# A change to a kernel

A Trainium2 kernel in raw Bass. Each change is traced through the code before it is run; then its result is given, and at the end why.

## The inputs

From the reference program:

~~~python
kernel_name = 'mk_seq_preln_d2_jaxref_r8_32ae03'
~~~

The reference program's inputs, by name, type and shape:

~~~text
L0_attn_x: float32 [8, 256, 256]
L0_attn_W: float32 [256, 256]
L0_attn_g1: float32 [16]
L0_attn_g2: float32 [16]
L0_attn_g3: float32 [16]
L0_ffn_gate_w: float32 [4, 256]
L0_ffn_w1: float32 [4, 512, 256]
L0_ffn_w3: float32 [4, 512, 256]
L0_ffn_w2: float32 [4, 256, 512]
L0_ffn_sw1: float32 [256, 256]
L0_ffn_sw3: float32 [256, 256]
L0_ffn_sw2: float32 [256, 256]
L1_attn_Wk: float32 [256, 256]
L1_attn_Wv: float32 [256, 256]
L1_attn_Wr: float32 [256, 256]
L1_attn_Wo: float32 [256, 256]
L1_attn_tm_k: float32 [1, 1, 256]
L1_attn_tm_v: float32 [1, 1, 256]
L1_attn_tm_r: float32 [1, 1, 256]
L1_attn_time_decay: float32 [256]
L1_attn_time_first: float32 [256]
L1_attn_ln_g: float32 [256]
L1_attn_ln_b: float32 [256]
L1_ffn_gate_w: float32 [8, 256]
L1_ffn_gate_b: float32 [8]
L1_ffn_w1: float32 [8, 512, 256]
L1_ffn_b1: float32 [8, 512]
L1_ffn_w2: float32 [8, 256, 256]
L1_ffn_b2: float32 [8, 256]
~~~

## The kernel

This version passes the check below. Parts that the changes do not touch are left out, as marked.

~~~python
from contextlib import ExitStack, contextmanager
import numpy as np
import concourse.bass as bass
from concourse import mybir
ALU = mybir.AluOpType
ACT = mybir.ActivationFunctionType
F32 = mybir.dt.float32
F32R = mybir.dt.float32r
AX_X = mybir.AxisListType.X
P = 128
B, T, D = 8, 256, 256
TOK = B * T
NT = TOK // P
KB = D // P
S = T // P
NH, DH = 16, 16
NP = NH // 2
LN_EPS = 1e-5
RMS_EPS = 1.1920928955078125e-07
def f32(ap):
    return ap.bitcast(F32)
def at_least(eng, semaphore, value):
    if not (isinstance(value, int) and value <= 0):
        eng.wait_ge(semaphore, value)
def upto(value, most):
    return min(value, most) if isinstance(value, int) else value
def split_product(pe, out, lhs, rhs, k_blocks):
    steps = [(a, c, k) for k in range(k_blocks) for a, c in ((0, 0), (0, 1), (1, 0))]
    for n, (a, c, k) in enumerate(steps):
        last = pe.matmul(out, lhs(a, k), rhs(c, k), start=(n == 0), stop=(n == len(steps) - 1))
    return last
def aggregate(dve, m, aggr_done):
    for t in range(NT):
        last = dve.bn_aggr(m.mv[:, t, :], m.bn6[:, t, :])
# ... lines 35 to 40 left out
    sb = lambda name, shape, dt=F32: ctx.enter_context(nc.sbuf_tensor(name, shape, dt))
    m.x_res = sb("x_res", [P, NT, D])
    m.ident = sb("ident", [P, P])
    m.bn6 = sb("bn6", [P, NT, 6])
    m.mv = sb("mv", [P, NT, 2])
    m.var_eps = sb("var_eps", [P, NT])
    m.rstd = sb("rstd", [P, NT])
# ... lines 48 to 56 left out
    m.banks = ctx.enter_context(nc.psum_tensor("banks", [P, 8, 512], F32))
# ... lines 58 to 64 left out
    x_here, id_zero, id_ready, half_ready, bn_done, aggr_done, eps_done, rstd_done = (
        nc.alloc_semaphore(n) for n in
        ("x_here", "id_zero", "id_ready", "half_ready", "bn_done", "aggr_done", "eps_done", "rstd_done"))
# ... lines 68 to 71 left out
        for half in range(2):
# ... lines 73 to 98 left out
        for name, to in (("count_up", m.count_up), ("group_starts", m.group_starts), ("token", m.token),
                         ("neg_row", m.neg_row), ("f0", m.expert_less["f0"]), ("f1", m.expert_less["f1"])):
# ... lines 101 to 115 left out
    sb = lambda name, shape, dt=F32: ctx.enter_context(nc.sbuf_tensor(f"a_{name}", shape, dt))
    sem = lambda name: nc.alloc_semaphore(f"a_{name}")
    w_stage, wt = sb("w_stage", [P, KB, D]), sb("wt", [P, KB, D])
# ... lines 119 to 125 left out
    sixteenth, mean_of = sb("sixteenth", [P, 8]), sb("mean_of", [P, 8])
    xn = sb("xn", [P, S, D])
    xt, wt_x, sq = sb("xt", [P, KB, T]), sb("wt_x", [P, KB, T]), sb("sq", [P, KB, T])
    ms_eps, rr, rr_wide = sb("ms_eps", [P, S * NH]), sb("rr", [P, S * NH]), sb("rr_wide", [P, S * NH, DH])
    ut, qt = sb("ut", [P, 2, KB, T]), sb("qt", [P, 2, 2, KB, T])
    vv, vs = sb("vv", [P, 2, S * NH, 2, DH]), sb("vs", [P, 2, S * NH, 2, DH])
# ... lines 132 to 141 left out
     eps_done, rstd_done, row_done, mean_done, w_ready) = (
# ... lines 143 to 150 left out
    scores = m.banks[:, 4:8, :].rearrange("p i (s t) -> p i s t", s=S)
    by_head = lambda tile, z: tile[:, z].rearrange("p (s k i e) r d -> p k e s i r d", s=S, k=KB, i=QH)
    def schedule(w):
        for step in (w.norm, w.turn_x, w.copy_x, w.heads, w.copy_w, w.mean_sq, w.root):
            step(0)
        for step in (w.norm, w.turn_x, w.copy_x, w.heads):
            step(1)
        for step in (w.spread, w.scale_u, w.make_q):
# ... lines 159 to 161 left out
        for step in (w.turn_u, w.take_v):
            step(0)
        for step in (w.copy_w, w.mean_sq, w.root):
# ... lines 165 to 212 left out
        last = NQ * B - 1
        for step in (w.take_out, w.rows, w.collect):
            step(last)
        for step in (w.turn_y, w.copy_y, w.project, w.add):
# ... lines 217 to 227 left out
        def norm(self, b): pass
# ... lines 229 to 234 left out
        def spread(self, b): pass
# ... lines 236 to 243 left out
        def ratio(self, n): pass
# ... lines 245 to 250 left out
        def project(self, b): pass
        def add(self, b): pass
# ... lines 253 to 286 left out
            def spread(self, b):
                pe.wait_ge(rr_ready, b + 1)
                at_least(pe, v_ready, b)
                at_least(pe, x1_done, b - 2)
                for k in range(KB):
                    for s in range(S):
                        at = s * NH + k * NH // KB
                        last = pe.matmul(own[:, k * T + s * P:k * T + (s + 1) * P],
                                         rr_wide[:, at:at + NH // KB, :].rearrange("p h d -> p (h d)"),
                                         m.ident[:], start=True, stop=True)
                last.then_inc(rr_in, 1)
# ... lines 298 to 355 left out
            def project(self, b):
                pe.wait_ge(yt_ready, b + 1)
                for s in range(S):
                    for k in range(KB):
                        last = pe.matmul(own[:, s * D:(s + 1) * D], yt[:, k, s * P:(s + 1) * P], w_g3[:, k, :],
                                         start=(k == 0), stop=(k == KB - 1))
                last.then_inc(proj_in, 1)
# ... lines 363 to 427 left out
            def norm(self, b):
                at_least(dve, xt_in, b)
                for s in range(S):
                    t = S * b + s
                    last = dve.tensor_scalar(xn[:, s, :], m.x_res[:, t, :], m.mv[:, t, 0:1],
                                             m.rstd[:, t:t + 1], ALU.subtract, ALU.mult)
                last.then_inc(xn_ready, 1)
# ... lines 435 to 490 left out
            def add(self, b):
                dve.wait_ge(proj_in, b + 1)
                two = m.x_res[:, S * b:S * b + S, :]
                dve.tensor_tensor(two, two, own.rearrange("p (s c) -> p s c", s=S), ALU.add).then_inc(x1_done, 1)
                dve.wait_ge(x1_done, b + 1)
                for t in range(S * b, S * b + S):
                    last = dve.bn_stats(m.bn6[:, t, :], m.x_res[:, t, :])
                last.then_inc(bn_done, 1)
        steps = [0]
        def then(ins):
            steps[0] += 1
            ins.then_inc(prep, 1)
            dve.wait_ge(prep, steps[0])
# ... lines 504 to 516 left out
        then(dve.scalar_tensor_tensor(out=gq_of[:, 1:2], in0=odd_f[:], scalar=1.0 / DH, in1=gq_col[:],
                                      op0=ALU.mult, op1=ALU.mult))
# ... lines 519 to 529 left out
        class Pool(Work):
            def root(self, b):
                pool.wait_ge(ms_ready, b + 1)
                pool.tensor_tensor(rr[:], ms_eps[:], m.neg_half[:, 0:S * NH], ALU.pow).then_inc(rr_found, 1)
                pool.wait_ge(rr_found, b + 1)
                at_least(pool, rr_in, b)
                pool.tensor_copy(rr_wide[:], rr[:].unsqueeze(2).broadcast_to([P, S * NH, DH])).then_inc(rr_ready, 1)
# ... lines 537 to 560 left out
    sb = lambda name, shape, dt=F32: ctx.enter_context(nc.sbuf_tensor(f"{v.tag}_{name}", shape, dt))
# ... lines 562 to 576 left out
def router_phase(nc, m, A, v, k, ctx):
    E, HS = v.experts, 256
    HSB = HS // P
    sb = lambda name, shape, dt=F32: ctx.enter_context(nc.sbuf_tensor(f"{v.tag}r_{name}", shape, dt))
    sem = lambda name: nc.alloc_semaphore(f"{v.tag}r_{name}")
    xn = sb("xn", [P, 2, S, D])
    xt_hi, xt_lo = sb("xt_hi", [P, 2, KB, S * P], F32R), sb("xt_lo", [P, 2, KB, S * P], F32R)
# ... lines 584 to 593 left out
        th, s1, h = (sb(n, [P, 2, HSB * S * P]) for n in ("th", "s1", "h"))
# ... lines 595 to 598 left out
     th_done, s1_done, h_done, hh_done, hl_done, down_done, added, hi_done, lo_done, gate_done, bias_done) = (
# ... lines 600 to 614 left out
        def slot(c, z, half):
            at = c if isinstance(c, int) else 1
            if v.shared and at > 0:
                w.second_h(c - 1, 1 - z)
            if at < C - 2:
                w.norm(c + 2, z, half + 1)
            if at < C - 1:
                w.turn(c + 1, 1 - z)
            w.products(c, z)
            if v.shared and at > 0:
                w.down(c - 1, 1 - z)
            w.weights(c, z, half)
# ... lines 627 to 640 left out
        def norm(self, c, z, half): pass
        def turn(self, c, z): pass
        def products(self, c, z): pass
# ... lines 644 to 659 left out
            def norm(self, c, z, half):
                sp.wait_ge(xn_ready, c + 1)
                sp.dma_start(k.xn_dram[0:TOK].rearrange("(c s p) d -> c p s d", s=S, p=P)[bass.ds(c, 1)].rearrange("c p s d -> p (c s) d"),
                             xn[:, z]).then_inc(stored[z], 16)
# ... lines 664 to 687 left out
            def turn(self, c, z):
                pe.wait_ge(xn_ready, c + 1)
                at_least(pe, xth, c)
                at_least(pe, xtl, c)
                for kb in range(KB):
                    for s in range(S):
                        last = pe.transpose(m.banks[:, 0, (kb * S + s) * P:(kb * S + s + 1) * P],
                                            xn[:, z, s, kb * P:(kb + 1) * P], m.ident[:])
                last.then_inc(xt_in_psum, 1)
# ... lines 697 to 731 left out
    def _(act):
        class Act(Work):
            def turn(self, c, z):
                act.wait_ge(xt_in_psum, c + 1)
                at_least(act, up_done, c - 1)
                act.activation(xt_hi[:, z].rearrange("p k t -> p (k t)"), m.banks[:, 0, :], ACT.Copy).then_inc(xth, 1)
            def products(self, c, z):
                if v.shared:
                    act.wait_ge(up_done, c + 1)
                    at_least(act, s1_done, c - 1)
                    act.activation(th[:, z], m.banks[:, 2 + 2 * z, :], ACT.Tanh, scale=v.slope / 2).then_inc(th_done, 1)
# ... lines 743 to 759 left out
    def _(dve):
        class Dve(Work):
            def norm(self, c, z, half):
                at_least(dve, xt_in_psum, c - 1)
                if not (isinstance(c, int) and c < 2):
                    dve.wait_ge(stored[z], 16 * half)
                for s in range(S):
                    at = bass.ds(S * c + s, 1)
                    last = dve.tensor_scalar(xn[:, z, s:s + 1, :], m.x_res[:, at, :], m.mv[:, at, 0],
                                             m.rstd[:, at], ALU.subtract, ALU.mult)
                last.then_inc(xn_ready, 1)
            def turn(self, c, z):
                dve.wait_ge(xth, c + 1)
                at_least(dve, up_done, c - 1)
                dve.tensor_tensor(xt_lo[:, z].rearrange("p k t -> p (k t)"), m.banks[:, 0, :],
                                  f32(xt_hi[:, z]).rearrange("p k t -> p (k t)"), ALU.subtract).then_inc(xtl, 1)
            def products(self, c, z):
# ... lines 777 to 779 left out
                if v.lin_bias:
                    ins = dve.tensor_tensor(out, lg, gate_b[:].unsqueeze(2).broadcast_to([P, E, S]), ALU.add)
                else:
                    ins = dve.tensor_copy(out, lg)
# ... lines 784 to 798 left out
            def down(self, c, z):
                dve.wait_ge(down_done, c + 1)
                two = m.x_res[:, bass.ds(S * c, S), :]
# ... lines 802 to 813 left out
        if v.lin_bias:
            flat = lambda t: t[0:2].rearrange("p e n -> p (e n)")
# ... lines 816 to 829 left out
def rank_phase(nc, m, v, k, ctx):
    E, NTL = v.experts, v.tiles
    I32, F16 = mybir.dt.int32, mybir.dt.float16
    sb = lambda name, shape, dt=F32: ctx.enter_context(nc.sbuf_tensor(f"{v.tag}k_{name}", shape, dt))
# ... lines 834 to 836 left out
    lg2, both, ex, diff, ex2 = (sb("lg2", [P, E, NT]), sb("both", [P, E, NT]), sb("ex", [P, E, NT]),
                                sb("diff", [P, NT]), sb("ex2", [P, NT]))
    total = sb("total", [P, NT])
    count, before, zeros = sb("count", [P, E, NT]), sb("before", [P, E, NT]), sb("zeros", [P, E * NT])
# ... lines 841 to 850 left out
    step, scalar_step, picks, ranked, rows_ready, listed, zeros_ready, tiles_known, first_plane = (
# ... lines 852 to 868 left out
    def _(pe):
        pe.wait_ge(ranked, 1)
        flat = both[:].rearrange("p e t -> p (e t)")
# ... lines 872 to 885 left out
    def _(dve):
        done = [0]
        def then(ins):
            done[0] += 1
            ins.then_inc(step, 1)
            dve.wait_ge(step, done[0])
# ... lines 892 to 916 left out
        flat = lambda t: t[:].rearrange("p e t -> p (e t)")
# ... lines 918 to 925 left out
        then(dve.scalar_tensor_tensor(out=base[:], in0=base[:], scalar=float(P), in1=before[:, :, 0],
                                      op0=ALU.mult, op1=ALU.subtract))
# ... lines 928 to 962 left out
def expert_phase(nc, m, v, k, ctx):
    HB, NTL, HID = v.hb, v.tiles, v.hidden
    GB, YB = 6, 4
    sb = lambda name, shape, dt=F32: ctx.enter_context(nc.sbuf_tensor(f"{v.tag}x_{name}", shape, dt))
    sem = lambda name: nc.alloc_semaphore(f"{v.tag}x_{name}")
    xg = sb("xg", [P, GB, D])
    xt_hi, xt_lo = sb("xt_hi", [P, 2, KB * P], F32R), sb("xt_lo", [P, 2, KB * P], F32R)
    th, s1, h = (sb(n, [P, 2, HID]) for n in ("th", "s1", "h"))
    ht_hi, ht_lo = sb("ht_hi", [P, 2, HID], F32R), sb("ht_lo", [P, 2, HID], F32R)
    yout = sb("yout", [P, YB, D])
    (xt_in_psum, xth, xtl, up_done, th_done, s1_done, h_done, ht_in_psum, hth, htl, down_done, y_done) = (
        sem(n) for n in
        "xt_in_psum xth xtl up_done th_done s1_done h_done ht_in_psum hth htl down_done y_done".split())
# ... lines 976 to 984 left out
    def schedule(w):
# ... lines 986 to 1025 left out
    def _(pe):
        class PE:
# ... lines 1028 to 1034 left out
            def up(self, t):
# ... lines 1036 to 1040 left out
                xt = (xt_hi, xt_lo)
# ... lines 1042 to 1095 left out
    def _(dve):
        class Dve:
# ... lines 1098 to 1110 left out
            def turn_h(self, t):
                dve.wait_ge(hth, t + 1)
                at_least(dve, down_done, t - 1)
                dve.scalar_tensor_tensor(out=ht_lo[:, t % 2, :], in0=h_turned, scalar=0.5, in1=f32(ht_hi[:, t % 2, :]),
                                         op0=ALU.mult, op1=ALU.subtract).then_inc(htl, 1)
            def down(self, t): pass
        schedule(Dve())
def gather_phase(nc, m, v, k, out, ctx):
    GB = 4
    sb = lambda name, shape, dt=F32: ctx.enter_context(nc.sbuf_tensor(f"{v.tag}c_{name}", shape, dt))
# ... lines 1121 to 1135 left out
    def _(dve):
        for t in range(NT):
            z, x_t = t % GB, m.x_res[:, t, :]
            for c in range(2):
                dve.wait_ge(gathered[z][c], 16 * (t // GB + 1))
                ins = dve.scalar_tensor_tensor(out=x_t, in0=y[:, z, c, :], scalar=k.weight[:, c, t:t + 1], in1=x_t,
                                               op0=ALU.mult, op1=ALU.add)
                if c == 0:
                    ins.then_inc(one_added, 1)
                    dve.wait_ge(one_added, t + 1)
                else:
                    ins.then_inc(both_added, 1)
    @block.sync
    def _(sp):
        for t in range(NT):
            sp.wait_ge(both_added, t + 1)
            sp.dma_start(out.rearrange("(t p) d -> p t d", p=P)[:, t, :], m.x_res[:, t, :]).then_inc(stored, 16)
        sp.wait_ge(stored, 16 * NT)
def planes_phase(nc, m, v, k, ctx):
    sb = lambda name, shape, dt=F32: ctx.enter_context(nc.sbuf_tensor(f"{v.tag}c_{name}", shape, dt))
    sem = lambda name: nc.alloc_semaphore(f"{v.tag}c_{name}")
    y = sb("y", [P, 2, NT, D])
    here = [[sem(f"here{c}{b}") for b in range(B)] for c in range(2)]
    weighed = [sem(f"weighed{c}") for c in range(2)]
    first_added, added, bn_done, aggr_done, eps_done, rstd_done = (
        sem(n) for n in "first_added added bn_done aggr_done eps_done rstd_done".split())
# ... lines 1162 to 1164 left out
    def _(act):
        for b in range(B):
            act.dma_start(y[:, 1, S * b:S * b + S, :], rows(k.y_dram[TOK:2 * TOK], b)).then_inc(here[1][b], 16)
        for b in range(B):
            for c in range(2):
                act.wait_ge(here[c][b], 16)
                for t in range(S * b, S * b + S):
                    last = act.activation(y[:, c, t, :], y[:, c, t, :], ACT.Copy, scale=k.weight[:, c, t:t + 1])
                last.then_inc(weighed[c], 1)
    @block.gpsimd
    def _(pool):
        for b in range(B):
            two = slice(S * b, S * b + S)
            pool.wait_ge(weighed[0], b + 1)
            pool.tensor_tensor(m.x_res[:, two, :], m.x_res[:, two, :], y[:, 0, two, :], ALU.add).then_inc(first_added, 1)
        pool.wait_ge(eps_done, 1)
        pool.tensor_tensor(m.rstd[:], m.var_eps[:], m.neg_half[:, 0:NT], ALU.pow).then_inc(rstd_done, 1)
    @block.vector
    def _(dve):
        for b in range(B):
            two = slice(S * b, S * b + S)
            dve.wait_ge(weighed[1], b + 1)
            dve.wait_ge(first_added, b + 1)
            dve.tensor_tensor(m.x_res[:, two, :], m.x_res[:, two, :], y[:, 1, two, :], ALU.add).then_inc(added, 1)
            dve.wait_ge(added, b + 1)
            for t in range(S * b, S * b + S):
                last = dve.bn_stats(m.bn6[:, t, :], m.x_res[:, t, :])
            last.then_inc(bn_done, 1)
        dve.wait_ge(bn_done, B)
        aggregate(dve, m, aggr_done)
        dve.tensor_scalar(m.var_eps[:], m.mv[:, :, 1], LN_EPS, None, ALU.add).then_inc(eps_done, 1)
    @block.sync
    def _(sp):
        for b in range(B):
# ... lines 1199 to 1295 stand in the diff
        for i, n in enumerate("kvro"):
            sp.dma_start(w_stage[:, i], A[f"W{n}T"].rearrange("(k p) n -> p k n", p=P)).then_inc(done["loaded"], 16)
        for i, n in enumerate("kvr"):
            sp.dma_start(tm[:, i, :], A[f"tm_{n}"].rearrange("(k p) -> p k", p=P),
                         allow_slow_non_contiguous=True).then_inc(done["loaded"], 16)
        for t, n in ((decay, "time_decay"), (first, "time_first"), (gain, "ln_g"), (shift, "ln_b")):
            sp.dma_start(t[:], A[n].rearrange("(k p) -> p k", p=P), allow_slow_non_contiguous=True).then_inc(done["loaded"], 16)
# ... lines 1303 to 1521 stand in the diff
                pool.tensor_tensor(num[:], e1a[:], e2v[:], ALU.add).then_inc(done["num_done"], 1)
# ... lines 1523 to 1533 stand in the diff
    with ExitStack() as ctx:
        m = shared_memory(nc, ctx)
        with phase(nc) as scope:
            setup_phase(nc, m, A, scope)
        with phase(nc) as scope:
            attention_phase(nc, m, A, scope)
        mixture_layer(nc, m, {name[3:]: ap for name, ap in A.items() if name.startswith("f0_")},
                      Mixture("f0", 4, 512, "all", True, 1.0, 0))
        with phase(nc) as scope:
            rwkv_phase(nc, m, A, scope)
        mixture_layer(nc, m, {name[3:]: ap for name, ap in A.items() if name.startswith("f1_")},
                      Mixture("f1", 8, 256, "two", False, 1.702, 1), out)
@contextmanager
def phase(nc):
    before = nc.snapshot_sems()
    with ExitStack() as scope:
        yield scope
    nc.clear_and_free_semaphores(nc.allocated_since(before))
    nc.all_engine_barrier()
def mixture_layer(nc, m, A, v, out=None):
# ... lines 1554 to 1566 left out
def laid_out(inputs):
# ... lines 1568 to 1570 left out
    a = {
        "L0_attn_x": i["L0_attn_x"].reshape(TOK, D),
# ... lines 1573 to 1584 left out
    for n in "kvro":
        a[f"W{n}T"] = turned(i[f"L1_attn_W{n}"])
    for n in ("tm_k", "tm_v", "tm_r", "time_decay", "time_first", "ln_g", "ln_b"):
        a[n] = i[f"L1_attn_{n}"].reshape(D)
    return {name: np.ascontiguousarray(v) for name, v in a.items()}
def kernel(**inputs):
# ... lines 1591 to 1594 left out
    A = {name[3:]: nc.dram_tensor(name, a.shape, mybir.dt.from_np(a.dtype), kind="ExternalInput").ap()
         for name, a in arrays.items()}
    out = nc.dram_tensor("out_x", (TOK, D), F32, kind="ExternalOutput").ap()
# ... lines 1598 to 1600 left out
~~~

## The check

Each version is built for the chip and then run in the instruction-level simulator with its race detector on. The run must end, and the outputs must be finite and agree with the reference within bounds. A version can fail by a data race, a semaphore race, a deadlock, NaN or inf, wrong values, a read of memory that it has not written, or a refusal by the build. The simulator fills memory that was never written with NaN and refuses most reads of bytes that still belong to an earlier tile. The race detector takes semaphore waits and drains, with what follows from them, as order. Queue order serves between TensorE's matmuls and transposes, except in the row-tile case below; on another engine it does not order a compute instruction's write after an earlier compute instruction's read, whatever the distance. It also counts as data races, when nothing orders them, two engines on one PSUM bank and 32-partition quadrant, reads included; two matmuls from different row tiles of one tiling mode into one bank and quadrant; and two Pool instructions in which different Q7 cores both read or both write the same 16 partitions, the cores being counted from each operand's start partition. A wait on an engine's compute instruction covers its earlier compute instructions. Most reads of SBUF or PSUM bytes last written under another tensor's name are refused, padding included.

## Change 1, to the kernel above

~~~diff
--- before.py
+++ after.py
@@ -1199,97 +1199,90 @@
             sp.dma_start(y[:, 0, S * b:S * b + S, :], rows(k.y_dram[0:TOK], b)).then_inc(here[0][b], 16)
 def rwkv_phase(nc, m, A, ctx):
     EB = KB
+    NEVER = -1e38
     sb = lambda name, shape, dt=F32: ctx.enter_context(nc.sbuf_tensor("r_" + name, shape, dt))
     sem = lambda name: nc.alloc_semaphore("r_" + name)
     w_stage, w_mixed = sb("w_stage", [P, 4, KB, D]), sb("w_mixed", [P, 3, 2, KB, D])
     w_hi, w_lo = sb("w_hi", [P, 3, 2, KB, D], F32R), sb("w_lo", [P, 3, 2, KB, D], F32R)
-    wo_hi, wo_lo = sb("wo_hi", [P, KB, D], F32R), sb("wo_lo", [P, KB, D], F32R)
+    wo_gain, wo_shift = sb("wo_gain", [P, EB, D]), sb("wo_shift", [P, EB, D])
     tm, tm_less = sb("tm", [P, 3, KB]), sb("tm_less", [P, 3, KB])
     decay, first, gain, shift = (sb(n, [P, EB]) for n in ("decay", "first", "gain", "shift"))
     grown = sb("grown", [P, EB])
-    mean_of = sb("mean_of", [P, P])
+    mean_of, cen_same, cen_other = sb("mean_of", [P, P]), sb("cen_same", [P, P]), sb("cen_other", [P, P])
+    neg_mean = sb("neg_mean", [P, NT])
     xn = sb("xn", [P, S, D])
     xt_hi, xt_lo = sb("xt_hi", [P, 2, KB, T + 1], F32R), sb("xt_lo", [P, 2, KB, T + 1], F32R)
-    ks, vs, th = (sb(n, [P, 2, EB, T]) for n in ("k", "v", "th"))
-    top, aa, bb = (sb(n, [P, EB, T + 1]) for n in ("top", "aa", "bb"))
-    less, ex = sb("less", [P, 4, EB, T]), sb("ex", [P, 4, EB, T])
-    dif, f2v, e2v, e1a, num, den, rden, wkv, c, sq, lnv, rw = (
-        sb(n, [P, EB, T]) for n in ("dif", "f2v", "e2v", "e1a", "num", "den", "rden", "wkv", "c", "sq", "lnv", "rw"))
+    kt, ku, vs = sb("kt", [P, 2, EB, T + 1]), sb("ku", [P, EB, T]), sb("vs", [P, EB, T])
+    th, s1 = sb("th", [P, EB, T]), sb("s1", [P, 2, EB, T])
+    less, sc, ab = sb("less", [P, 2, EB, T]), sb("sc", [P, 3, EB, T]), sb("ab", [P, 2, EB, T + 1])
+    dif, rel, ex = sb("dif", [P, EB, T]), sb("rel", [P, 2, EB, T]), sb("ex", [P, 2, EB, T])
+    e2v, e1a, num, den, rden, wkv, sq, rw = (
+        sb(n, [P, EB, T]) for n in ("e2v", "e1a", "num", "den", "rden", "wkv", "sq", "rw"))
     ve, rstd = sb("ve", [P, S]), sb("rstd", [P, S])
-    rw_hi, rw_lo = sb("rw_hi", [P, EB, T], F32R), sb("rw_lo", [P, EB, T], F32R)
-    names = ("loaded exp_decay half mixed whi wlo edges xn_ready xt_in_psum xth xtl kvr_done evac top_done dif_done "
-             "less_done exp_done f2v_done e2v_done aa_done bb_done e1a_done num_done e1b_done den_done rden_done wkv_done "
-             "mean_done c_done sq_done var_done ve_done rstd_done t_done ln_done rw_done rwh rwl out_done x_done "
-             "bn_done aggr_done eps_done next_rstd prep spread")
+    names = ("loaded prep exp_decay mixed_k mixed_v mixed_r whi wlo wo_ready edges centre_ready grown_ready neg_mean_ready "
+             "xn_ready xt_in_psum xth xtl r_done k_done v_done th_done s1_done k_ready ku_ready v_ready "
+             "top_done less_done sc_done dif_done rel_done ex_done f2v_done e2v_done scan_done e1a_done num_done "
+             "e1b_done den_done rden_done wkv_done centred sq_done rw_done shifted shift_added var_done ve_done rstd_done "
+             "out_done x_done bn_done aggr_done eps_done next_rstd")
     done = {n: sem(n) for n in names.split()}
-    NEVER = -1e38
-    def schedule(eng, w):
-        def slot(b, z, first=False, last=False):
-            if not last:
-                w.turn(b + 1, 1 - z)
-            if not first:
+    flat = lambda t: t.rearrange("p e t -> p (e t)")
+    top, k_in = kt[:, 1], kt[:, 0, :, 0:T]
+    bank = lambda n: m.banks[:, n, :]
+    def schedule(w):
+        def front(b):
+            w.turn(b)
+            w.split_x(b)
+        w.norm(0)
+        front(0)
+        w.norm(1)
+        w.products(0)
+        for b in range(B):
+            if b + 1 < B:
+                front(b + 1)
+            if b > 0:
                 w.centre(b - 1)
-            w.scores(b, z)
-            if not last:
-                w.second_x(b + 1, 1 - z)
-            if not first:
+            w.scores(b)
+            if b > 0:
+                w.square(b - 1)
+            w.grow(b)
+            w.gap(b)
+            if b > 0:
+                w.gate(b - 1)
+                w.shift(b - 1)
+            w.clamp(b)
+            if b > 0:
+                w.add_shift(b - 1)
+                w.project(b - 1)
                 w.vary(b - 1)
-            if not last:
-                w.products(b + 1, 1 - z, (0, 1))
-            w.weigh(b, z)
-            if not first:
-                w.epsilon(b - 1)
-                w.spread(b - 1)
-            if not last:
-                w.products(b + 1, 1 - z, (2,))
+            if b + 2 < B:
+                w.norm(b + 2)
+            if b + 1 < B:
+                w.products(b + 1)
+            w.scan(b)
             w.divide(b)
-            if not first:
-                w.norm(b - 1, 1 - z)
-            w.ratio(b)
-            if not isinstance(b, int) or b >= 2:
-                w.add(b - 2)
-            if not first:
-                w.second_rw(b - 1)
-            w.mean(b)
-            if not first:
-                w.out(b - 1)
-        w.turn(0, 0)
-        w.second_x(0, 0)
-        w.products(0, 0, (0, 1, 2))
-        slot(0, 0, first=True)
-        slot(1, 1)
-        with eng.Fori(0, (B - 4) // 2) as i:
-            slot(2 * i + 2, 0)
-            slot(2 * i + 3, 1)
-        slot(B - 2, 0)
-        slot(B - 1, 1, last=True)
-        w.add(B - 2)
-        w.centre(B - 1)
-        w.vary(B - 1)
-        w.epsilon(B - 1)
-        w.spread(B - 1)
-        w.norm(B - 1, 1)
-        w.second_rw(B - 1)
-        w.out(B - 1)
-        w.add(B - 1)
+            if b > 0:
+                w.add(b - 1)
+        for step in (w.centre, w.square, w.gate, w.shift, w.add_shift, w.project, w.vary, w.add):
+            step(B - 1)
     class Work:
+        def norm(self, b): pass
+        def turn(self, b): pass
+        def split_x(self, b): pass
+        def products(self, b): pass
+        def scores(self, b): pass
+        def grow(self, b): pass
+        def gap(self, b): pass
+        def clamp(self, b): pass
+        def scan(self, b): pass
+        def divide(self, b): pass
+        def centre(self, b): pass
+        def square(self, b): pass
+        def gate(self, b): pass
+        def shift(self, b): pass
+        def add_shift(self, b): pass
+        def project(self, b): pass
+        def vary(self, b): pass
         def add(self, b): pass
-        def second_x(self, b, z): pass
-        def second_rw(self, b): pass
-        def ratio(self, b): pass
-        def epsilon(self, b): pass
-        def spread(self, b): pass
-        def divide(self, b): pass
-        def scores(self, b, z): pass
-        def centre(self, b): pass
-        def turn(self, b, z): pass
-        def vary(self, b): pass
-        def weigh(self, b, z): pass
-        def norm(self, b, z): pass
-        def products(self, b, z, kinds): pass
-        def mean(self, b): pass
-        def out(self, b): pass
-    flat = lambda t: t.rearrange("p e t -> p (e t)")
     block = ctx.enter_context(nc.Block())
     @block.sync
     def _(sp):
@@ -1303,219 +1296,239 @@
     @block.tensor
     def _(pe):
         class PE(Work):
-            def turn(self, b, z):
+            def turn(self, b):
                 pe.wait_ge(done["xn_ready"], b + 1)
                 at_least(pe, done["xth"], b)
                 at_least(pe, done["xtl"], b)
                 for kb in range(KB):
                     for s in range(S):
-                        last = pe.transpose(m.banks[:, 0, (kb * S + s) * P:(kb * S + s + 1) * P],
+                        last = pe.transpose(bank(0)[:, (kb * S + s) * P:(kb * S + s + 1) * P],
                                             xn[:, s, kb * P:(kb + 1) * P], m.ident[:])
                 last.then_inc(done["xt_in_psum"], 1)
-            def products(self, b, z, kinds):
+            def products(self, b):
                 pe.wait_ge(done["xth"], b + 1)
                 pe.wait_ge(done["xtl"], b + 1)
-                at_least(pe, done["evac"], 3 * b)
                 xt, w = (xt_hi, xt_lo), (w_hi, w_lo)
-                for kind in kinds:
+                for kind, free, made in ((2, "th_done", "r_done"), (0, "ku_ready", "k_done"), (1, "v_ready", "v_done")):
+                    if b == 0:
+                        pe.wait_ge(done["wlo"], (2, 3, 1)[kind])
+                    at_least(pe, done[free], b)
                     for eb in range(EB):
                         last = split_product(
-                            pe, m.banks[:, 1 + kind, eb * T:(eb + 1) * T],
+                            pe, bank(1 + kind)[:, eb * T:(eb + 1) * T],
                             lambda a, j: w[a][:, kind, j // KB, j % KB, eb * P:(eb + 1) * P],
-                            lambda a, j: xt[a][:, z, j % KB, 1 - j // KB:T + 1 - j // KB], 2 * KB)
-                    last.then_inc(done["kvr_done"], 1)
-            def mean(self, b):
+                            lambda a, j: xt[a][:, b % 2, j % KB, 1 - j // KB:T + 1 - j // KB], 2 * KB)
+                    last.then_inc(done[made], 1)
+            def centre(self, b):
                 pe.wait_ge(done["wkv_done"], b + 1)
-                at_least(pe, done["c_done"], b)
+                at_least(pe, done["rw_done"], b)
+                at_least(pe, done["sq_done"], b)
                 for eb in range(EB):
-                    last = pe.matmul(m.banks[:, 4, 0:T], mean_of[:], wkv[:, eb, :], start=(eb == 0), stop=(eb == EB - 1))
-                last.then_inc(done["mean_done"], 1)
+                    for other in range(EB):
+                        last = pe.matmul(bank(4)[:, eb * T:(eb + 1) * T], (cen_same if other == eb else cen_other)[:],
+                                         wkv[:, other, :], start=(other == 0), stop=(other == EB - 1))
+                last.then_inc(done["centred"], 1)
+            def shift(self, b):
+                pe.wait_ge(done["s1_done"], b + 1)
+                at_least(pe, done["shift_added"], b)
+                for s in range(S):
+                    for eb in range(EB):
+                        last = pe.matmul(bank(7)[:, s * D:(s + 1) * D], s1[:, b % 2, eb, s * P:(s + 1) * P],
+                                         wo_shift[:, eb, :], start=(eb == 0), stop=(eb == EB - 1))
+                last.then_inc(done["shifted"], 1)
+            def project(self, b):
+                pe.wait_ge(done["rw_done"], b + 1)
+                at_least(pe, done["x_done"], b)
+                for s in range(S):
+                    for eb in range(EB):
+                        last = pe.matmul(bank(6)[:, s * D:(s + 1) * D], rw[:, eb, s * P:(s + 1) * P],
+                                         wo_gain[:, eb, :], start=(eb == 0), stop=(eb == EB - 1))
+                last.then_inc(done["out_done"], 1)
             def vary(self, b):
                 pe.wait_ge(done["sq_done"], b + 1)
                 at_least(pe, done["ve_done"], b)
                 for s in range(S):
                     for eb in range(EB):
-                        last = pe.matmul(m.banks[:, 5, s:s + 1], sq[:, eb, s * P:(s + 1) * P], mean_of[:, 0:1],
+                        last = pe.matmul(bank(5)[:, s:s + 1], sq[:, eb, s * P:(s + 1) * P], mean_of[:, 0:1],
                                          start=(eb == 0), stop=(eb == EB - 1))
                 last.then_inc(done["var_done"], 1)
-            def spread(self, b):
-                pe.wait_ge(done["rstd_done"], b + 1)
-                at_least(pe, done["t_done"], b)
-                for s in range(S):
-                    last = pe.matmul(m.banks[:, 7, s * P:(s + 1) * P], rstd[:, s:s + 1].broadcast_to([P, P]), m.ident[:],
-                                     start=True, stop=True)
-                last.then_inc(done["spread"], 1)
-            def out(self, b):
-                pe.wait_ge(done["rwh"], b + 1)
-                pe.wait_ge(done["rwl"], b + 1)
-                at_least(pe, done["x_done"], b)
-                r, w = (rw_hi, rw_lo), (wo_hi, wo_lo)
-                for s in range(S):
-                    last = split_product(pe, m.banks[:, 6, s * D:(s + 1) * D],
-                                         lambda a, kb: r[a][:, kb, s * P:(s + 1) * P],
-                                         lambda a, kb: w[a][:, kb, :], EB)
-                last.then_inc(done["out_done"], 1)
-        pe.wait_ge(done["wlo"], 2)
-        schedule(pe, PE())
+        pe.wait_ge(done["centre_ready"], 1)
+        pe.wait_ge(done["wo_ready"], 1)
+        pe.wait_ge(done["edges"], 1)
+        schedule(PE())
     @block.scalar
     def _(act):
         class Act(Work):
-            def turn(self, b, z):
+            def norm(self, b):
+                at_least(act, done["xt_in_psum"], b)
+                for s in range(S):
+                    t = S * b + s
+                    last = act.activation(xn[:, s, :], m.x_res[:, t, :], ACT.Identity, bias=neg_mean[:, t:t + 1],
+                                          scale=m.rstd[:, t:t + 1])
+                last.then_inc(done["xn_ready"], 1)
+            def split_x(self, b):
                 act.wait_ge(done["xt_in_psum"], b + 1)
-                at_least(act, done["kvr_done"], 3 * (b - 1))
-                act.activation(xt_hi[:, z, :, 1:T + 1], m.banks[:, 0, :].rearrange("p (k t) -> p k t", k=KB),
+                at_least(act, done["v_done"], b - 1)
+                act.activation(xt_hi[:, b % 2, :, 1:T + 1], bank(0).rearrange("p (k t) -> p k t", k=KB),
                                ACT.Copy).then_inc(done["xth"], 1)
-            def products(self, b, z, kinds):
-                at_least(act, done["wkv_done"], b - 1)
+            def products(self, b):
+                act.wait_ge(done["r_done"], b + 1)
+                at_least(act, done["s1_done"], b)
+                act.activation(flat(th[:]), bank(3), ACT.Tanh, scale=0.5).then_inc(done["th_done"], 1)
+                act.wait_ge(done["th_done"], b + 1)
                 at_least(act, done["rw_done"], b - 1)
-                for kind in kinds:
-                    to, func, scale = ((ks, ACT.Copy, 1.0), (vs, ACT.Copy, 1.0), (th, ACT.Tanh, 0.5))[kind]
-                    act.wait_ge(done["kvr_done"], 3 * b + kind + 1)
-                    act.activation(flat(to[:, z]), m.banks[:, 1 + kind, :], func, scale=scale).then_inc(done["evac"], 1)
-            def scores(self, b, z):
+                at_least(act, done["shifted"], b - 1)
+                act.activation(flat(s1[:, b % 2]), flat(th[:]), ACT.Copy, bias=1.0).then_inc(done["s1_done"], 1)
+                act.wait_ge(done["k_done"], b + 1)
+                at_least(act, done["less_done"], b)
+                act.activation(k_in, bank(1).rearrange("p (e t) -> p e t", e=EB), ACT.Copy).then_inc(done["k_ready"], 1)
+                at_least(act, done["dif_done"], b)
+                for eb in range(EB):
+                    last = act.activation(ku[:, eb, :], bank(1)[:, eb * T:(eb + 1) * T], ACT.Identity, bias=first[:, eb:eb + 1])
+                last.then_inc(done["ku_ready"], 1)
+                act.wait_ge(done["v_done"], b + 1)
+                at_least(act, done["e2v_done"], b)
+                act.activation(flat(vs[:]), bank(2), ACT.Copy).then_inc(done["v_ready"], 1)
+            def square(self, b):
+                act.wait_ge(done["centred"], b + 1)
+                at_least(act, done["var_done"], b)
+                act.activation(flat(sq[:]), bank(4), ACT.Square).then_inc(done["sq_done"], 1)
+            def grow(self, b):
                 act.wait_ge(done["less_done"], b + 1)
-                at_least(act, done["wkv_done"], b)
-                act.activation(ex[:], less[:], ACT.Exp).then_inc(done["exp_done"], 1)
-            def centre(self, b):
-                act.wait_ge(done["c_done"], b + 1)
-                at_least(act, done["var_done"], b)
-                act.activation(sq[:], c[:], ACT.Square).then_inc(done["sq_done"], 1)
-            def norm(self, b, z):
-                act.wait_ge(done["rw_done"], b + 1)
-                at_least(act, done["out_done"], b)
-                act.activation(rw_hi[:], rw[:], ACT.Copy).then_inc(done["rwh"], 1)
+                at_least(act, done["scan_done"], b)
+                act.activation(sc[:, 1:3], less[:], ACT.Exp).then_inc(done["sc_done"], 1)
+            def clamp(self, b):
+                act.wait_ge(done["dif_done"], b + 1)
+                act.activation(rel[:, 0], dif[:], ACT.Relu)
+                act.activation(rel[:, 1], dif[:], ACT.Relu, scale=-1.0).then_inc(done["rel_done"], 1)
+                act.wait_ge(done["rel_done"], b + 1)
+                at_least(act, done["num_done"], b)
+                at_least(act, done["den_done"], b)
+                act.activation(ex[:], rel[:], ACT.Exp, scale=-1.0).then_inc(done["ex_done"], 1)
         act.preload_act_table(ACT.Exp)
+        act.wait_ge(done["neg_mean_ready"], 1)
         act.wait_ge(done["loaded"], 16 * 11)
         act.activation(grown[:], decay[:], ACT.Exp).then_inc(done["exp_decay"], 1)
-        act.wait_ge(done["mixed"], 6)
-        act.activation(w_hi[:], w_mixed[:], ACT.Copy)
-        act.activation(wo_hi[:], w_stage[:, 3], ACT.Copy).then_inc(done["whi"], 1)
-        schedule(act, Act())
+        for kind, made in ((2, "mixed_r"), (0, "mixed_k"), (1, "mixed_v")):
+            act.wait_ge(done[made], KB)
+            act.activation(w_hi[:, kind], w_mixed[:, kind], ACT.Copy).then_inc(done["whi"], 1)
+        schedule(Act())
     @block.vector
     def _(dve):
         class Dve(Work):
-            def turn(self, b, z):
-                at_least(dve, done["xt_in_psum"], b)
-                for s in range(S):
-                    at = bass.ds(S * b + s, 1)
-                    last = dve.tensor_scalar(xn[:, s:s + 1, :], m.x_res[:, at, :], m.mv[:, at, 0],
-                                             m.rstd[:, at], ALU.subtract, ALU.mult)
-                last.then_inc(done["xn_ready"], 1)
-            def second_x(self, b, z):
+            def split_x(self, b):
                 dve.wait_ge(done["xth"], b + 1)
-                at_least(dve, done["kvr_done"], 3 * (b - 1))
-                dve.tensor_tensor(xt_lo[:, z, :, 1:T + 1], m.banks[:, 0, :].rearrange("p (k t) -> p k t", k=KB),
-                                  f32(xt_hi[:, z, :, 1:T + 1]), ALU.subtract).then_inc(done["xtl"], 1)
-            def scores(self, b, z):
-                dve.wait_ge(done["evac"], 3 * b + 3)
-                at_least(dve, done["less_done"], b)
+                at_least(dve, done["v_done"], b - 1)
+                dve.tensor_tensor(xt_lo[:, b % 2, :, 1:T + 1], bank(0).rearrange("p (k t) -> p k t", k=KB),
+                                  f32(xt_hi[:, b % 2, :, 1:T + 1]), ALU.subtract).then_inc(done["xtl"], 1)
+            def scores(self, b):
+                dve.wait_ge(done["k_ready"], b + 1)
                 for eb in range(EB):
-                    last = dve.tensor_tensor_scan(top[:, eb, 1:T + 1], grown[:, eb:eb + 1].broadcast_to([P, T]),
-                                                  ks[:, z, eb, :], NEVER, ALU.add, ALU.max)
+                    last = dve.tensor_tensor_scan(top[:, eb, 1:T + 1], grown[:, eb:eb + 1].broadcast_to([P, T]), k_in[:, eb, :], NEVER, ALU.add, ALU.max)
                 last.then_inc(done["top_done"], 1)
                 dve.wait_ge(done["top_done"], b + 1)
-                for eb in range(EB):
-                    last = dve.scalar_tensor_tensor(out=dif[:, eb, :], in0=ks[:, z, eb, :], scalar=first[:, eb:eb + 1],
-                                                    in1=top[:, eb, 0:T], op0=ALU.add, op1=ALU.subtract)
-                last.then_inc(done["dif_done"], 1)
-                at_least(dve, done["exp_done"], b)
-                dve.tensor_tensor(less[:, 2], top[:, :, 0:T], top[:, :, 1:T + 1], ALU.subtract)
-                dve.tensor_tensor(less[:, 3], ks[:, z], top[:, :, 1:T + 1], ALU.subtract)
-                dve.wait_ge(done["dif_done"], b + 1)
-                dve.tensor_scalar(less[:, 0], dif[:], 0.0, None, ALU.min)
-                dve.tensor_scalar(less[:, 1], dif[:], -1.0, 0.0, ALU.mult, ALU.min).then_inc(done["less_done"], 1)
-            def weigh(self, b, z):
-                def then(ins, name):
-                    ins.then_inc(done[name], 1)
-                    dve.wait_ge(done[name], b + 1)
-                dve.wait_ge(done["exp_done"], b + 1)
-                then(dve.tensor_tensor(f2v[:], ex[:, 3], vs[:, z], ALU.mult), "f2v_done")
-                for eb in range(EB):
-                    last = dve.tensor_tensor_scan(aa[:, eb, 1:T + 1], ex[:, 2, eb, :], f2v[:, eb, :], 0.0, ALU.mult, ALU.add)
-                last.then_inc(done["aa_done"], 1)
-                for eb in range(EB):
-                    last = dve.tensor_tensor_scan(bb[:, eb, 1:T + 1], ex[:, 2, eb, :], ex[:, 3, eb, :], 0.0, ALU.mult, ALU.add)
-                last.then_inc(done["bb_done"], 1)
+                at_least(dve, done["sc_done"], b)
+                dve.tensor_tensor(less[:], kt[:, :, :, 0:T], kt[:, 1:2, :, 1:T + 1].broadcast_to([P, 2, EB, T]),
+                                  ALU.subtract).then_inc(done["less_done"], 1)
+            def gap(self, b):
+                dve.wait_ge(done["ku_ready"], b + 1)
+                at_least(dve, done["rel_done"], b)
+                dve.tensor_tensor(dif[:], ku[:], top[:, :, 0:T], ALU.subtract).then_inc(done["dif_done"], 1)
+            def scan(self, b):
+                dve.wait_ge(done["f2v_done"], b + 1)
+                at_least(dve, done["e1a_done"], b)
+                for kind in range(2):
+                    for eb in range(EB):
+                        last = dve.tensor_tensor_scan(ab[:, kind, eb, 1:T + 1], sc[:, 2, eb, :], sc[:, kind, eb, :], 0.0,
+                                                      ALU.mult, ALU.add)
+                last.then_inc(done["scan_done"], 1)
             def divide(self, b):
                 def then(ins, name):
                     ins.then_inc(done[name], 1)
                     dve.wait_ge(done[name], b + 1)
-                dve.wait_ge(done["bb_done"], b + 1)
-                then(dve.tensor_tensor(den[:], ex[:, 1], bb[:, :, 0:T], ALU.mult), "e1b_done")
-                then(dve.tensor_tensor(den[:], den[:], ex[:, 0], ALU.add), "den_done")
+                dve.wait_ge(done["scan_done"], b + 1)
+                dve.wait_ge(done["ex_done"], b + 1)
+                then(dve.tensor_tensor(den[:], ex[:, 0], ab[:, 1, :, 0:T], ALU.mult), "e1b_done")
+                then(dve.tensor_tensor(den[:], den[:], ex[:, 1], ALU.add), "den_done")
                 then(dve.reciprocal(rden[:], den[:]), "rden_done")
-            def ratio(self, b):
                 dve.wait_ge(done["num_done"], b + 1)
-                at_least(dve, done["mean_done"], b)
+                at_least(dve, done["centred"], b)
                 dve.tensor_tensor(wkv[:], num[:], rden[:], ALU.mult).then_inc(done["wkv_done"], 1)
-            def centre(self, b):
-                dve.wait_ge(done["mean_done"], b + 1)
-                at_least(dve, done["sq_done"], b)
-                dve.tensor_tensor(c[:], wkv[:], m.banks[:, 4, 0:T].unsqueeze(1).broadcast_to([P, EB, T]),
-                                  ALU.subtract).then_inc(done["c_done"], 1)
-            def epsilon(self, b):
+            def gate(self, b):
+                dve.wait_ge(done["centred"], b + 1)
+                dve.wait_ge(done["sq_done"], b + 1)
+                dve.wait_ge(done["s1_done"], b + 1)
+                at_least(dve, done["out_done"], b)
+                dve.tensor_tensor(flat(rw[:]), bank(4), flat(s1[:, b % 2]), ALU.mult).then_inc(done["rw_done"], 1)
+            def add_shift(self, b):
+                dve.wait_ge(done["shifted"], b + 1)
+                two = m.x_res[:, S * b:S * b + S, :]
+                dve.tensor_tensor(two, two, bank(7).rearrange("p (s c) -> p s c", s=S), ALU.add).then_inc(done["shift_added"], 1)
+            def vary(self, b):
                 dve.wait_ge(done["var_done"], b + 1)
                 at_least(dve, done["rstd_done"], b)
-                dve.tensor_scalar(ve[:], m.banks[:, 5, 0:S], LN_EPS, None, ALU.add).then_inc(done["ve_done"], 1)
-            def norm(self, b, z):
-                dve.wait_ge(done["spread"], b + 1)
-                dve.tensor_tensor(lnv[:], c[:], m.banks[:, 7, 0:T].unsqueeze(1).broadcast_to([P, EB, T]), ALU.mult).then_inc(done["t_done"], 1)
-                dve.wait_ge(done["t_done"], b + 1)
-                for eb in range(EB):
-                    last = dve.tensor_scalar(lnv[:, eb, :], lnv[:, eb, :], gain[:, eb:eb + 1], shift[:, eb:eb + 1],
-                                             ALU.mult, ALU.add)
-                last.then_inc(done["ln_done"], 1)
-                dve.wait_ge(done["ln_done"], b + 1)
-                at_least(dve, done["rwh"], b)
-                dve.scalar_tensor_tensor(out=flat(rw[:]), in0=flat(th[:, z]), scalar=1.0, in1=flat(lnv[:]),
-                                         op0=ALU.add, op1=ALU.mult).then_inc(done["rw_done"], 1)
-            def second_rw(self, b):
-                dve.wait_ge(done["rwh"], b + 1)
-                at_least(dve, done["out_done"], b)
-                dve.tensor_tensor(rw_lo[:], rw[:], f32(rw_hi[:]), ALU.subtract).then_inc(done["rwl"], 1)
+                dve.tensor_scalar(ve[:], bank(5)[:, 0:S], LN_EPS, None, ALU.add).then_inc(done["ve_done"], 1)
             def add(self, b):
                 dve.wait_ge(done["out_done"], b + 1)
-                two = m.x_res[:, bass.ds(S * b, S), :]
-                dve.tensor_tensor(two, two, m.banks[:, 6, :].rearrange("p (s c) -> p s c", s=S), ALU.add).then_inc(done["x_done"], 1)
+                dve.wait_ge(done["rstd_done"], b + 1)
+                dve.wait_ge(done["shift_added"], b + 1)
+                for s in range(S):
+                    x_t = m.x_res[:, S * b + s, :]
+                    last = dve.scalar_tensor_tensor(out=x_t, in0=bank(6)[:, s * D:(s + 1) * D], scalar=rstd[:, s:s + 1],
+                                                    in1=x_t, op0=ALU.mult, op1=ALU.add)
+                last.then_inc(done["x_done"], 1)
                 dve.wait_ge(done["x_done"], b + 1)
-                for s in range(S):
-                    at = bass.ds(S * b + s, 1)
-                    last = dve.bn_stats(m.bn6[:, at, :].rearrange("p a c -> p (a c)"),
-                                        m.x_res[:, at, :].rearrange("p a c -> p (a c)"))
+                for t in range(S * b, S * b + S):
+                    last = dve.bn_stats(m.bn6[:, t, :], m.x_res[:, t, :])
                 last.then_inc(done["bn_done"], 1)
+        dve.scalar_tensor_tensor(out=neg_mean[:], in0=m.mv[:, :, 0], scalar=-1.0, in1=m.rstd[:], op0=ALU.mult,
+                                 op1=ALU.mult).then_inc(done["neg_mean_ready"], 1)
         dve.wait_ge(done["loaded"], 16 * 11)
         dve.tensor_scalar(tm_less[:], tm[:], -1.0, 1.0, ALU.mult, ALU.add).then_inc(done["prep"], 1)
         dve.tensor_scalar(gain[:], gain[:], 0.5, None, ALU.mult)
         dve.tensor_scalar(shift[:], shift[:], 0.5, None, ALU.mult).then_inc(done["prep"], 1)
-        dve.wait_ge(done["exp_decay"], 1)
         dve.wait_ge(done["prep"], 2)
-        dve.tensor_scalar(grown[:], grown[:], -1.0, None, ALU.mult).then_inc(done["prep"], 1)
-        for kind in range(3):
+        for n, (kind, made) in enumerate(((2, "mixed_r"), (0, "mixed_k"), (1, "mixed_v"))):
             for kb in range(KB):
                 dve.tensor_scalar(w_mixed[:, kind, 0, kb, :], w_stage[:, kind, kb, :], tm[:, kind, kb:kb + 1], None, ALU.mult)
                 dve.tensor_scalar(w_mixed[:, kind, 1, kb, :], w_stage[:, kind, kb, :], tm_less[:, kind, kb:kb + 1], None,
-                                  ALU.mult).then_inc(done["mixed"], 1)
-        dve.wait_ge(done["whi"], 1)
-        dve.tensor_tensor(w_lo[:], w_mixed[:], f32(w_hi[:]), ALU.subtract).then_inc(done["wlo"], 1)
-        dve.tensor_tensor(wo_lo[:], w_stage[:, 3], f32(wo_hi[:]), ALU.subtract).then_inc(done["wlo"], 1)
+                                  ALU.mult).then_inc(done[made], 1)
+            if n > 0:
+                before = (2, 0)[n - 1]
+                dve.wait_ge(done["whi"], n)
+                dve.tensor_tensor(w_lo[:, before], w_mixed[:, before], f32(w_hi[:, before]), ALU.subtract).then_inc(done["wlo"], 1)
+        dve.wait_ge(done["whi"], 3)
+        dve.tensor_tensor(w_lo[:, 1], w_mixed[:, 1], f32(w_hi[:, 1]), ALU.subtract).then_inc(done["wlo"], 1)
+        for eb in range(EB):
+            dve.tensor_scalar(wo_gain[:, eb, :], w_stage[:, 3, eb, :], gain[:, eb:eb + 1], None, ALU.mult)
+            last = dve.tensor_scalar(wo_shift[:, eb, :], w_stage[:, 3, eb, :], shift[:, eb:eb + 1], None, ALU.mult)
+        last.then_inc(done["wo_ready"], 1)
         dve.wait_ge(done["edges"], 1)
-        schedule(dve, Dve())
+        dve.wait_ge(done["exp_decay"], 1)
+        dve.tensor_scalar(grown[:], grown[:], -1.0, None, ALU.mult).then_inc(done["grown_ready"], 1)
+        dve.wait_ge(done["grown_ready"], 1)
+        schedule(Dve())
         dve.wait_ge(done["bn_done"], B)
         aggregate(dve, m, done["aggr_done"])
         dve.tensor_scalar(m.var_eps[:], m.mv[:, :, 1], LN_EPS, None, ALU.add).then_inc(done["eps_done"], 1)
     @block.gpsimd
     def _(pool):
         class Pool(Work):
+            def grow(self, b):
+                pool.wait_ge(done["sc_done"], b + 1)
+                pool.wait_ge(done["v_ready"], b + 1)
+                at_least(pool, done["scan_done"], b)
+                pool.tensor_tensor(sc[:, 0], sc[:, 1], vs[:], ALU.mult).then_inc(done["f2v_done"], 1)
+            def clamp(self, b):
+                pool.wait_ge(done["ex_done"], b + 1)
+                pool.tensor_tensor(e2v[:], ex[:, 1], vs[:], ALU.mult).then_inc(done["e2v_done"], 1)
             def vary(self, b):
                 pool.wait_ge(done["ve_done"], b + 1)
-                at_least(pool, done["spread"], b)
+                at_least(pool, done["x_done"], b)
                 pool.tensor_tensor(rstd[:], ve[:], m.neg_half[:, 0:S], ALU.pow).then_inc(done["rstd_done"], 1)
-            def weigh(self, b, z):
-                pool.wait_ge(done["exp_done"], b + 1)
-                pool.wait_ge(done["evac"], 3 * b + 3)
-                pool.tensor_tensor(e2v[:], ex[:, 0], vs[:, z], ALU.mult).then_inc(done["e2v_done"], 1)
-                pool.wait_ge(done["aa_done"], b + 1)
-                pool.tensor_tensor(e1a[:], ex[:, 1], aa[:, :, 0:T], ALU.mult).then_inc(done["e1a_done"], 1)
+            def scan(self, b):
+                pool.wait_ge(done["scan_done"], b + 1)
+                pool.tensor_tensor(e1a[:], ex[:, 0], ab[:, 0, :, 0:T], ALU.mult).then_inc(done["e1a_done"], 1)
                 pool.wait_ge(done["e1a_done"], b + 1)
                 pool.wait_ge(done["e2v_done"], b + 1)
                 at_least(pool, done["wkv_done"], b)
@@ -1523,11 +1536,12 @@
         for part in (xt_hi, xt_lo):
             pool.memset(f32(part[:, :, :, 0]), 0.0)
         pool.memset(top[:, :, 0], NEVER)
-        pool.memset(aa[:, :, 0], 0.0)
-        pool.memset(mean_of[:], 1.0 / D)
-        pool.memset(bb[:, :, 0], 0.0).then_inc(done["edges"], 1)
+        pool.memset(ab[:, :, :, 0], 0.0)
+        pool.memset(cen_other[:], -1.0 / D)
+        pool.memset(mean_of[:], 1.0 / D).then_inc(done["edges"], 1)
         pool.wait_ge(done["edges"], 1)
-        schedule(pool, Pool())
+        pool.tensor_tensor(cen_same[:], m.ident[:], mean_of[:], ALU.subtract).then_inc(done["centre_ready"], 1)
+        schedule(Pool())
         pool.wait_ge(done["eps_done"], 1)
         pool.tensor_tensor(m.rstd[:], m.var_eps[:], m.neg_half[:, 0:NT], ALU.pow).then_inc(done["next_rstd"], 1)
 def build_program(nc, A, out):
~~~

### Trace

1. The hunks, in order.
 - Tiles: `wo_hi/wo_lo` become `wo_gain/wo_shift`. New tiles are `cen_same`, `cen_other`, `neg_mean`, `kt`, `ku`, `s1`, `sc`, `ab`, `rel`. The double buffers of k, v and th go. There are 54 semaphores.
 - Schedule: the `Fori` becomes an unrolled loop over B=8.
 - PE: bank 4 is now centred wkv, bank 7 the shift product, bank 6 the gain product, bank 5 the variance; banks 0 to 3 keep their use.
 - Act: takes over norm, s1, ku and relu; `square` stays on Act and now reads bank 4.
 - DVE: `scores`, `gap`, `scan`, `divide`, `gate`, `add_shift`, `add`, and new weight preparation.
 - Pool: f2v into `sc[:, 0]`, e2v, e1a, `cen_same`.

2. Start-up. Does anything wait in a circle? DVE issues `neg_mean` first and Act waits on it. Act then waits for `loaded` 176, which is 4+3+4 = 11 DMAs. `mixed_r`, `mixed_k` and `mixed_v` each receive KB=2 increments, and Act waits for 2. DVE waits `whi` 1, then 2, then 3, for kinds 2, 0, 1, and raises `wlo` in that order. PE waits `(2, 3, 1)[kind]`: kind 2 gives 1, kind 0 gives 2, kind 1 gives 3. Each matches. Act reaches its schedule without PE, and Pool's memsets wait for nothing, so `wo_ready`, `edges` and `centre_ready` all arrive.

3. Same-engine reads in the preparation. `tm_less`, `gain` and `shift` are read after `dve.wait_ge(done["prep"], 2)`, and the increment on `shift` covers `gain`. `grown` is negated after `exp_decay` and used after the `grown_ready` wait. `cen_same` reads `mean_of` after Pool's `edges` wait.

4. x path. `norm(b)` writes `xn` after `xt_in_psum` >= b, so turn(b-1) has read it. The order is norm(0), front(0), norm(1). In trip b, front(b+1) precedes norm(b+2), which needs `xt_in_psum` b+2, and turn(b+1) supplies it. `turn` waits `xth` and `xtl` >= b before bank 0. `xt_hi[b % 2]` is overwritten after `v_done` >= b-1; v is the last of the three products, so products(b-2) is complete. Column 0 was set by Pool and PE waits `edges`. In value, x*rstd + (-mean*rstd) is the old subtraction and scaling.

5. Banks 1 to 3. Only Act reads them. PE waits `th_done`, `ku_ready` and `v_ready` >= b. Bank 1 has two readers, k_in and ku, and `ku_ready` comes from the later one. All closed.

6. `top` is now single and read by `gap(b-1)` on DVE, then rewritten by `scores(b)`. `scores(b)` waits only `k_ready` b+1, and Act's `at_least(act, done["dif_done"], b)` stands after the k_ready copy. Is the scan's write free to race with the gap's read? Act issued clamp(b-1) earlier, with `act.wait_ge(done["dif_done"], b)` in effect, before products(b). The k_ready copy therefore already carries that order. For b=1, clamp(0) waits dif_done 1 and products(1) follows in the same trip. No race. `k_in` is overwritten after `less_done` >= b, which follows the scan.

7. `less`: input one is `kt[:, :, :, 0:T]`, which never touches the unwritten `kt[:, 0, :, T]`. Input two broadcasts `kt[:, 1:2, :, 1:T+1]`, three free dimensions with steps 0, 257, 1, which fits the three-dimensional patterns that the Trainium skill gives for tensor_tensor on its page on DVE scalar operands and state. less[0] = k - top and less[1] = previous top - top. After exp, sc[1] and sc[2] are the old ex[3] and ex[2]. The scans give aa from sc[0] and bb from sc[1].

8. `rel` is written by Act in clamp(b) and was read by Act's own ex in clamp(b-1), a write after a read on one engine. clamp(b) waits `dif_done` b+1; DVE reaches gap(b) only after divide(b-1), which waited `ex_done` b. Ordered. `ex` is overwritten after `num_done` and `den_done` >= b, covering e1a, e2v, e1b and the addition. `dif` waits `rel_done`, whose increment follows both relus.

9. Signs: ex[0] = exp(-relu(dif)) weighs the past and ex[1] = exp(-relu(-dif)) the present. `e1a` uses ex[0]*ab[0], `e2v` uses ex[1]*vs, and den = ex[0]*bb + ex[1]. The pair is swapped from before, and all four users are swapped with it. At t=0 dif is about 1e38, finite, and its exponential is 0; den = 1.

10. Pool reuse. `e2v` and `e1a` are rewritten after num(b-1) read them on Pool. Pool's `ex_done` b+1 wait follows Act's `num_done` >= b. `sc[:, 0]` waits `scan_done`. `vs` waits `e2v_done`, behind f2v in Pool order. `sc[:, 1:3]` waits `scan_done` >= b, and the scan itself waited `f2v_done`.

11. DVE reuse. `ab` waits `e1a_done` >= b, and the DVE reader was waited through `e1b_done`. `rden(b)` overwrites what the wkv product (b-1) read; gate(b-1) waited `centred` b, which PE raised after `wkv_done` b. `wkv` waits `centred` >= b.

12. Bank 4. Square(b) on Act and gate(b) on DVE both read it; gate waits `sq_done` b+1 first, and centre(b+1) waits `rw_done` and `sq_done` >= b+1. The groups for eb=0 and eb=1 run one after another in the bank, so the second start clears bits but no data. Value: (I - 1/D) on its own block and -1/D on the other gives wkv minus the mean over 256.

13. `s1[b % 2]` is overwritten after `rw_done` and `shifted` >= b-1; at products(b+1), gate(b-1) and shift(b-1) have been issued in the same trip. `th` waits `s1_done` >= b and s1 waits `th_done`. `ACT.Copy` with an immediate bias 1.0 fits the affine the Trainium skill describes for ACTIVATE; its tables page notes special Copy operand handling, without forbidding it. Small doubt remains.

14. Output. Per token, rstd*sum(c*s1*W*gain/2) + sum(s1*W*shift/2) equals the old expression. `rstd[:, s:s + 1]` has tokens on partitions, as bank 5 does. `add` waits `out_done`, `rstd_done` and `shift_added`; only in0 is in PSUM. Pool's rstd waits `x_done` >= b, and ve waits `rstd_done`. `add_shift(b)` writes x_res after `shifted`, behind `s1_done`, behind norm(b) on Act.

15. Deadlock, trip b=3. PE: turn(4), centre(2), shift(2), project(2), vary(2), products(4). DVE: split(4), scores(3), gap(3), gate(2), add_shift(2), vary(2), scan(3), divide(3), add(2). Act: split(4), square(2), grow(3), clamp(3), norm(5), products(4). Pool: grow(3), clamp(3), vary(2), scan(3). Every wait points back in this order. At b=7, front, norm and products are skipped, and the tail runs step(7) in the same order. Space shrinks: k, v and th took 12 KiB doubled.

16. Weighing. No failing place is found. The riskiest access is the rewrite of the single `top` after `gap`, closed by `act.wait_ge(done["dif_done"], b + 1)` in clamp ahead of products. What is left is the Copy bias operand and rounding in the plain fp32 products. The forecast is a pass.

Verdict before the run: it passes the check (chance of passing: 88 in 100).

### Result

The version passed the check.

## Why change 1 passed

A near version failed with a data race:

~~~text
PsumBankConflict: PSUM bank conflict (core 0): DVE READ(banks) and the earlier Activation READ(banks) both use PSUM bank 4, partitions 0-31, and nothing orders them: the earlier instruction is Activation instruction #439 and engine DVE is only synchronized with Activation instructions through #438.
Prior Instruction I-12137 : ACT Activation wait:S[r_centred]>=1 out=[dt.float32@r_sq_set:[[512, 128], [1, 512]]] in=[dt.float32@banks_set+2048:[[4096, 128], [1, 512]], 0, 1, 0] func=ActivationFunctionType.Square  update:S[r_sq_done]++1
[cut]
~~~

From that version to this one:

~~~diff
--- before.py
+++ after.py
@@ -1457,4 +1457,5 @@
             def gate(self, b):
                 dve.wait_ge(done["centred"], b + 1)
+                dve.wait_ge(done["sq_done"], b + 1)
                 dve.wait_ge(done["s1_done"], b + 1)
                 at_least(dve, done["out_done"], b)
~~~

The most fragile place is PSUM bank 4. Before the change, only DVE read it: `centre` subtracted the mean, and Act squared the SBUF tile `c`. Now two engines read the bank directly: Act through `act.activation(flat(sq[:]), bank(4), ACT.Square)` and DVE through `dve.tensor_tensor(flat(rw[:]), bank(4), ...)`. Both become ready on the same `centred` count, so that semaphore does not order them against each other. The schedule's issuing `square` before `gate` orders nothing across engines.

The line that keeps them apart is `dve.wait_ge(done["sq_done"], b + 1)` in `gate`. The near version lacks exactly this line. Its message names the Square (`wait:S[r_centred]>=1`, so b=0) and a DVE read of bank 4, with DVE synchronized with Activation only through #438, one short of Square's #439. The remaining `s1_done` wait cannot help, because s1 for that block was issued earlier on Act. PE's waits on `rw_done` and `sq_done` before the next `centre` protect only the rewrite of the bank.

The deciding rule comes from the stated check and the message: two engines on one bank and quadrant need an order, reads included. The Trainium skill's PSUM page reports the same read-against-read collision on trn2.

The trace in hindsight. The forecast was right. Step 12 decided it: it names both readers of bank 4 and closes the pair with the `sq_done` b+1 wait, the very line whose absence the near version's run exposes. One detail is false: step 6 calls `top` "now single", but the old code already allocated it as `[P, EB, T + 1]`, without a double buffer; the order that step derives for its rewrite holds. The recount gives 54 semaphores, 11 loading DMAs (176) and 12 KiB for the doubled k, v and th tiles. The doubt in step 13 about `ACT.Copy` with `bias=1.0`, and the one in step 16 about plain fp32 products, are settled for this check by the pass; neither is settled for the chip, which was not run.

To carry over. When a change makes a second engine read a PSUM bank that one engine read before, look for a wait between the two readers themselves; a shared wait on the producing matmul leaves them unordered.
